# A change to a kernel

A Trainium2 kernel in raw Bass for eight cores. Each change is traced through the code before it is run; then its result is given, and at the end why.

## The inputs

From the reference program:

~~~python
kernel_name = 'mk_seq_postln_d1_jaxref_2048_57afba'
def setup_inputs(seed: int = 0):
    np.random.seed(seed)
    _w = jnp.asarray
    def _L0_attn_setup():
        import jax, jax.numpy as jnp
        import numpy as np
        B, SQ, H = (2, 2048, 2048)
        NH = 16
        HN = H // NH
        key = jax.random.key(seed)
        ks = jax.random.split(key, 6)
        query = jax.random.normal(ks[0], (B, SQ, H), dtype=jnp.float32)
        k_in = jax.random.normal(ks[1], (B, SQ, H), dtype=jnp.float32)
        v_in = jax.random.normal(ks[2], (B, SQ, H), dtype=jnp.float32)
        Wqkv = jax.random.normal(ks[3], (3 * H, H), dtype=jnp.float32) * (1.0 / np.sqrt(H))
        Wproj = jax.random.normal(ks[4], (H, H), dtype=jnp.float32) * (1.0 / np.sqrt(H))
        bproj = jnp.zeros((H,), dtype=jnp.float32)
        return {'query': query, 'key': k_in, 'value': v_in, 'Wqkv': Wqkv, 'Wproj': Wproj, 'bproj': bproj}
    _L0_attn_in = _L0_attn_setup()
    def _L0_ffn_setup():
        import jax, jax.numpy as jnp
        import numpy as np
        _FP4_LUT = jnp.array([0.0, 0.5, 1.0, 1.5, 2.0, 3.0, 4.0, 6.0, -0.0, -0.5, -1.0, -1.5, -2.0, -3.0, -4.0, -6.0], dtype=jnp.float32)
        GROUP_SIZE = 128
        EPS = 1e-06
        def _dequant_fp4(packed_i32, scales_f16, group_size):
            out_f, in_p = packed_i32.shape
            w = packed_i32.astype(jnp.uint32)
            shifts = jnp.arange(8, dtype=jnp.uint32) * 4
            nib = w[:, :, None] >> shifts & jnp.uint32(15)
            vals = _FP4_LUT[nib.astype(jnp.int32)].reshape(out_f, in_p * 8)
            s = scales_f16.astype(jnp.float32).T
            s_full = jnp.repeat(s, group_size, axis=1)
            return vals * s_full
        key = jax.random.key(seed)
        k1, k2, k3, k4, k5 = jax.random.split(key, 5)
        B, S, H, I = (4, 2048, 2048, 5632)
        x = jax.random.normal(k1, (B, S, H), dtype=jnp.float32)
        gate_up_packed = jax.random.randint(k2, (2 * I, H // 8), 0, 2147483647, dtype=jnp.int32)
        gate_up_scales = jax.random.uniform(k3, (H // GROUP_SIZE, 2 * I), dtype=jnp.float32).astype(jnp.float16)
        down_packed = jax.random.randint(k4, (H, I // 8), 0, 2147483647, dtype=jnp.int32)
        down_scales = jax.random.uniform(k5, (I // GROUP_SIZE, H), dtype=jnp.float32).astype(jnp.float16)
        return {'x': x, 'gate_up_packed': gate_up_packed, 'gate_up_scales': gate_up_scales, 'down_packed': down_packed, 'down_scales': down_scales}
    _L0_ffn_in = _L0_ffn_setup()
    _d = {
        "L0_attn_query": _L0_attn_in["query"],
        "L0_attn_key": _L0_attn_in["key"],
        "L0_attn_value": _L0_attn_in["value"],
        "L0_attn_Wqkv": _L0_attn_in["Wqkv"],
        "L0_attn_Wproj": _L0_attn_in["Wproj"],
        "L0_attn_bproj": _L0_attn_in["bproj"],
        "L0_ffn_gate_up_packed": _L0_ffn_in["gate_up_packed"],
        "L0_ffn_gate_up_scales": _L0_ffn_in["gate_up_scales"],
        "L0_ffn_down_packed": _L0_ffn_in["down_packed"],
        "L0_ffn_down_scales": _L0_ffn_in["down_scales"],
    }
    _x0 = _d["L0_attn_query"]
    _d["L0_attn_query"] = jax.random.normal(jax.random.fold_in(jax.random.key(seed), 1), (4, 4096, 2048), dtype=_x0.dtype)
    del _x0
    return _d
~~~

## The kernel

This version passes the check below. Parts that the changes do not touch are left out, as marked.

~~~python
import collections
import math
import numpy as np
import concourse.bass as bass
import concourse.mybir as mybir
from concourse.bass_utils import run_bass_kernel_spmd
F32 = mybir.dt.float32
F16 = mybir.dt.float16
BF16 = mybir.dt.bfloat16
I32 = mybir.dt.int32
U16 = mybir.dt.uint16
AF = mybir.ActivationFunctionType
AX = mybir.AxisListType
ALU = mybir.AluOpType
B, SQ, H, NH, HN, I = 4, 4096, 2048, 16, 128, 5632
TOK = SQ // 2
HC = H // 128
NORM = 1.0 / math.sqrt(HN)
SLOTS = 8
STEPS = 128
CHUNKS = 8
GROUPS = 40
GROUP_UNITS = 32
STEP_UNITS = 10
QBLOCKS = STEPS // 16
# ... lines 26 to 33 stand in the diff
PAIR_BANKS = (0, 2, 6, 4)
def group_offset(ch):
    return 6 * ch if ch <= 4 else 24 + 4 * (ch - 4)
def group_kinds(ch):
    return ("K0", "K1", "V0", "V1", "Q0", "Q1") if ch < 4 else ("K0", "K1", "V0", "V1")
def step_of(n):
    s, i = divmod(n, STEPS)
# ... lines 41 to 46 stand in the diff
def groups_done(n):
    if n < 0:
        return GROUPS
    s, i = divmod(n, STEPS)
# ... lines 51 to 53 left out
def weights_stored(u):
    return 16 * sum(1 if v < GU_OPS else 2 for v in range(u % 2, u + 1, 2))
# ... lines 56 to 58 left out
def res_slot(r):
    return 3 if r == TILES - 1 else r % 3
def down_base(ch, oc):
    return (ch * 4 + oc) * 14
# ... lines 63 to 76 stand in the diff
def pool_sems(nc, tag):
    return {**{n: nc.alloc_semaphore(tag + n) for n in POOL_ONE},
            **{n: several(nc, tag + n, k) for n, k in POOL_SEVERAL.items()}}
# ... lines 80 to 85 left out
class Mem:
    def __init__(self, nc):
        def dram(name, shape, dt, kind="Internal"):
            return nc.dram_tensor(name, shape, dt, kind=kind).ap()
        ein = "ExternalInput"
        self.d_x = dram("xc", [B, CHUNKS, 128, HC, 512], F32, ein)
        self.d_xrows = dram("xrows", [TOK, H], F32, ein)
# ... lines 93 to 99 stand in the diff
        self.d_dsc = dram("dsc", [2 * DN_UT, 128, 1024], F16, ein)
        self.d_out = dram("out", [TOK, H], F32, "ExternalOutput")
        self.d_ctx = dram("ctx_scr", [TOK, H], BF16)
        self.d_wgu = dram("wgu_scr", [GU_OPS, 128, 4096], BF16)
# ... lines 104 to 114 stand in the diff
        self.statY = [at(c0 + 544 + 96 * j, f"statY{j}", [128, 4, 6], F32) for j in range(4)]
        self.aggY = [at(c0 + 928 + 32 * j, f"aggY{j}", [128, 2], F32) for j in range(4)]
        self.msY = [at(c0 + 1056 + 32 * j, f"msY{j}", [128, 2], F32) for j in range(4)]
        self.rmsY = [at(c0 + 1184 + 32 * j, f"rmsY{j}", [128, 1], F32) for j in range(4)]
        self.aggF = [at(c0 + 1312 + 32 * j, f"aggF{j}", [128, 2], F32) for j in range(4)]
        self.rstdF = [at(c0 + 1440 + 32 * j, f"rstdF{j}", [128, 1], F32) for j in range(4)]
        r1 = 18112
# ... lines 122 to 129 stand in the diff
        r3 = r2 + 41088
        r4 = r3 + 41088
        r5 = r4 + 32768
        self.K = [at(r, f"K{j}", [128, 2, SQ], BF16) for j, r in enumerate((r2, r3))]
        self.V = [at(r + 16384, f"V{j}", [128, 32, 2, 129], BF16) for j, r in enumerate((r2, r3))]
        self.Q = [at(r + 32896, f"Q{j}", [128, 2, TOK], BF16) for j, r in enumerate((r2, r3))]
        self.xr = [at(r2 + 8192 * j, f"xr{j}", [128, H], F32) for j in range(2)]
        self.r1 = at(r2 + 16384, "r1", [128, H], F32)
        self.h1f = [at(r2 + 24576 + 8192 * j, f"h1f{j}", [128, H], F32) for j in range(2)]
        self.y = [at(r2 + 8192 * j, f"y{j}", [128, H], F32) for j in range(4)]
        self.wgu = [at(r3 + 8192 * j, f"wgu{j}", [128, 4, 4, 256], BF16) for j in range(WGU_RING)]
        self.pk = [at(r4 + 2048 * j, f"pk{j}", [128, 512], I32) for j in range(2)]
        self.sc = [at(r4 + 4096 + 2048 * j, f"sc{j}", [128, 1024], F16) for j in range(2)]
# ... lines 143 to 149 stand in the diff
        self.res = [at(r2 + 32768, "res0", [128, H], F32),
                    at(r3 + 32768, "res1", [128, H], F32),
                    at(r4 + 16384, "res2", [128, H], F32),
# ... lines 153 to 159 left out
        self.rcpx = at(r5 + 11648, "rcpx", [128, 4], F32)
        self.okb = at(r5 + 11680, "okb", [128, 1], BF16)
        self.flag = at(r5 + 11712, "flag", [128, 1], I32)
# ... lines 163 to 169 stand in the diff
        self.epsF = at(r5 + 10336, "epsF", [128, 1], F32)
        def psum(name, cols):
            return nc.alloc_psum_tensor(name, [128, cols], F32)
# ... lines 173 to 175 left out
    def bank(self, b):
        t, o = ((self.pS[0], b) if b < 2 else (self.pS[1], b - 2) if b < 4
                else (self.pC, b - 4) if b < 6 else (self.pJ[b - 6], 0))
        return t[:, o * 512:(o + 1) * 512]
    def weights(self, u):
        return self.bits[u % 2][:].bitcast(BF16)
def pe_projections(t, S, M, s):
    pair = s % 2
    for ch in range(CHUNKS):
        gc = s * CHUNKS + ch
        x = M.x[gc % 2]
        for k, kind in enumerate(group_kinds(ch)):
            g = s * GROUPS + group_offset(ch) + k
            out = M.bank(6 + g % 2)
            h = int(kind[1])
            if g >= 2:
                t.wait_ge(S.proj_evac, g - 1)
            if s == 0 and ch == 0 and kind == "V0":
                t.wait_ge(S.wv_in, 16)
            if s == 0 and ch == 0 and kind == "Q0":
                t.wait_ge(S.wq_in, 16)
            if s == 1 and ch == 0 and kind == "K0":
                t.wait_ge(S.w1_in, 48)
            if kind[0] == "V":
                for tt in range(2):
                    for hc in range(HC):
                        mm = t.matmul(out[:, tt * 256:(tt + 1) * 256],
                                      x[:, hc, (2 * h + tt) * 128:(2 * h + tt + 1) * 128],
                                      M.wq[:, pair, 1, hc, :],
                                      start=(hc == 0), stop=(hc == HC - 1), skip_group_check=True)
                        if tt == 1 and hc == HC - 1:
                            mm.then_inc(S.proj_done, 1)
                        yield 1
            else:
                part = 0 if kind[0] == "K" else 2
                for hc in range(HC):
                    if kind == "K0" and hc % 4 == 0:
                        t.wait_ge(S.x_in[(gc % 2) * 4 + hc // 4], 16 * (gc // 2 + 1))
                        if s == 0 and ch == 0:
                            t.wait_ge(S.wk_in[hc // 4], 16)
                    mm = t.matmul(out, M.wq[:, pair, part, hc, h * 128:(h + 1) * 128],
                                  x[:, hc, :], start=(hc == 0), stop=(hc == HC - 1))
                    if hc == HC - 1:
                        mm.then_inc(S.proj_done, 1)
# ... lines 220 to 225 stand in the diff
                i = ((2 * s + l) * 16 + qt) * 8 + kc
                if i >= 2:
                    t.wait_ge(S.max_read, i - 1)
# ... lines 229 to 233 left out
def pe_flag(t, S, M):
    t.wait_ge(S.ok_done, 1)
    t.matmul(M.bank(4)[:, 0:1], M.ones[:], M.okb[:], start=True, stop=True).then_inc(S.ok_sum, 1)
def pe_scores(t, S, M, n, exact):
    s, l, qc, p = step_of(n)
    if l == 0 and qc == 0 and p % 2 == 0:
        t.wait_ge(S.proj_evac, s * GROUPS + group_offset(p // 2 + 1))
    if n >= 2:
        t.wait_ge(S.exp_done, n - 1)
    for h in range(2):
        kt = 2 * p + h
        mm = t.matmul(M.pS[n % 2][:, h * 512:(h + 1) * 512],
                      M.K[s % 2][:, l, kt * 128:(kt + 1) * 128],
                      M.Q[s % 2][:, l, qc * 512:(qc + 1) * 512], start=True, stop=not exact)
        if exact:
            mm = t.matmul(M.pS[n % 2][:, h * 512:(h + 1) * 512], M.ones[0:3, :],
                          M.nrow[:, l, qc * 512:(qc + 1) * 512], start=False, stop=True)
    mm.then_inc(S.scores_done, 1)
def pe_context(t, S, M, n):
    s, l, qc, p = step_of(n)
    t.wait_ge(S.exp_done, n + 1)
    if n == 0:
        t.wait_ge(S.consts, 1)
    if p == 0 and n >= 16:
        t.wait_ge(S.ctx_evac, n // 16)
    for h in range(2):
        for qt in range(4):
            o = (qt // 2) * 512 + (qt % 2) * 129
            mm = t.matmul(M.pC[:, o:o + 129],
                          M.P[n % 3][:, h * 512 + qt * 128:h * 512 + (qt + 1) * 128],
                          M.V[s % 2][:, 2 * p + h, l, :],
                          start=(p == 0 and h == 0 and qt % 2 == 0),
# ... lines 266 to 315 stand in the diff
    if op == 0:
        t.wait_ge(S.h1t_in[ch % 2], 64 * (ch // 2 + 1))
    if op >= 4:
        t.wait_ge(S.h_done, kc - 3)
# ... lines 320 to 330 stand in the diff
                      start=(kt == 0), stop=(kt == HC - 1))
    mm.then_inc(S.gate_done, 1)
    for kt in range(HC):
        mm = t.matmul(M.bank(b + 1), w[:, kt % 4, kt // 4, 128:256], M.h1T[ch % 2][:, :, kt, :],
                      start=(kt == 0), stop=(kt == HC - 1))
    mm.then_inc(S.up_done, 1)
def pe_down(t, S, M, ch, oc):
    for ut in range(DN_UT):
        du = (ch * 4 + oc) * DN_UT + ut
        t.wait_ge(S.wd_in[du % WD_RING], 16 * (du // WD_RING + 1))
        if oc == 0:
            if ut == 0:
                t.wait_ge(S.h_done, GU_OPS * ch + 42)
            t.wait_ge(S.h_done, GU_OPS * ch + 4 * ut + 4)
# ... lines 345 to 348 left out
        for tt in range(4):
            for j in range(4):
                mm = t.matmul(M.bank((oc % 2) * 4 + tt),
# ... lines 352 to 354 left out
            if ut == DN_UT - 1 or tt == 3:
                mm.then_inc(S.down_done, 1)
def pe_down_last(t, S, M):
    first = (4 * FCH - 1) * DN_UT
    t.wait_ge(S.y_evac, 16 * (FCH - 1) + 8)
    for tt in range(4):
        for ut in range(DN_UT):
            du = first + ut
            if tt == 0 and ut < WD_RING:
                t.wait_ge(S.wd_in[du % WD_RING], 16 * (du // WD_RING + 1))
            elif tt == 0:
                t.wait_ge(S.wdx_in[ut - WD_RING], 16)
            w = M.wd[du % WD_RING] if ut < WD_RING else M.wdx[ut - WD_RING]
            for j in range(4):
                mm = t.matmul(M.bank(4 + tt), M.hffnT[:, 4 * ut + j, tt * 128:(tt + 1) * 128],
                              w[:, j, :], start=(ut == 0 and j == 0),
                              stop=(ut == DN_UT - 1 and j == 3))
        mm.then_inc(S.down_done, 1)
def pe_program(t, S, M, exact):
    for _ in pe_projections(t, S, M, 0):
        pass
    for s in range(SLOTS):
        if exact:
            pe_row_max(t, S, M, s)
        if exact or s == 0:
# ... lines 380 to 414 stand in the diff
def act_proj_evac(a, S, M, g):
    s, k = divmod(g, GROUPS)
    ch = 0
# ... lines 418 to 422 left out
    if s >= 2 and k == 0:
        a.wait_ge(S.pv_done, (s - 1) * STEPS)
    bank = M.bank(6 + g % 2)
    if kind[0] == "V":
        kt = 4 * ch + 2 * h
        out = M.V[s % 2][:, kt:kt + 2, :, 0:128]
        bank = bank.rearrange("p (t l d) -> p t l d", t=2, l=2)
    else:
        out = (M.K if kind[0] == "K" else M.Q)[s % 2][:, h, ch * 512:(ch + 1) * 512]
    a.copy(out=out, in_=bank).then_inc(S.proj_evac, 1)
def act_exp(a, S, M, n):
    a.wait_ge(S.scores_done, n + 1)
    if n >= 3:
# ... lines 436 to 460 stand in the diff
        a.wait_ge(S.h_done, kc - 1)
    a.activation(out=M.sg[kc % 2][:], in_=M.bank(PAIR_BANKS[kc % 4]), func=AF.Silu, bias=0.0,
                 scale=2.0 ** 14).then_inc(S.silu_done, 1)
def act_y_evac(a, S, M, ch, oc):
    for tt in range(4):
        last = ch == FCH - 1 and oc == 3
        a.wait_ge(S.down_done, down_base(ch, oc) + (1 if last else DN_UT) + tt)
        if oc == 0 and ch >= 1:
            a.wait_ge(S.f_part, 8 * (ch - 1) + 2 * tt + 1)
        a.copy(out=M.y[tt][:, oc * 512:(oc + 1) * 512],
               in_=M.bank((oc % 2) * 4 + tt)).then_inc(S.y_evac, 1)
def act_program(a, S, M, exact):
    a.wait_ge(S.consts, 1)
    g = 0
# ... lines 475 to 500 stand in the diff
    v.wait_ge(S.pk_in[u % 2], 32 * (u // 2 + 1))
    if u >= 2:
        v.wait_ge(S.wt_stored[u % 2], weights_stored(u - 2))
    pk = M.pk[u % 2][:]
    bits = M.bits[u % 2]
    for j in range(4):
# ... lines 507 to 510 left out
        mm = v.tensor_scalar(out=M.sgn[:, j * 512:(j + 1) * 512], in0=pk,
                             scalar1=12 - 4 * j, scalar2=0x80008000 - (1 << 32),
                             op0=ALU.logical_shift_left, op1=ALU.bitwise_and)
    mm.then_inc(S.deq_part, 1)
# ... lines 515 to 522 left out
def dve_ctx_evac(v, S, M, c):
    v.wait_ge(S.pv_done, 16 * (c + 1))
    ctx = M.pC[:].rearrange("p (b k) -> p b k", b=2)[:, :, 0:258]
    ctx = ctx.rearrange("p b (t d) -> p b t d", t=2)
    v.reciprocal(out=M.rcp[:, c], in_=ctx[:, :, :, 128]).then_inc(S.rcp_done, 1)
    if c >= 2:
        v.wait_ge(S.ctx_stored[c % 2], 16 * (c // 2))
    v.wait_ge(S.rcp_done, c + 1)
    v.tensor_tensor(out=M.ctxg[c % 2][:].rearrange("p (b t) d -> p b t d", b=2),
                    in0=ctx[:, :, :, 0:128],
                    in1=M.rcp[:, c].unsqueeze(3).to_broadcast([128, 2, 2, 128]),
                    op=ALU.mult).then_inc(S.ctx_evac, 1)
def dve_row_max(v, S, M, s):
    if s >= 1:
        v.wait_ge(S.nrow_out, 96 * s)
    for l in range(2):
        for qt in range(16):
            i = (2 * s + l) * 16 + qt
            q = M.nmq[:, l, qt, :]
            if i >= 1:
                v.wait_ge(S.nm_done, i)
            for kc in range(8):
                v.wait_ge(S.max_scores, 8 * i + kc + 1)
                v.tensor_reduce(out=M.mx[:, kc:kc + 1], in_=M.bank(6 + (8 * i + kc) % 2),
                                axis=AX.X, op=ALU.max).then_inc(S.max_read, 1)
            v.wait_ge(S.max_read, 8 * i + 8)
            v.tensor_reduce(out=M.nm[:, 0:1], in_=M.mx[:], axis=AX.X, op=ALU.max,
                            negate=True).then_inc(S.max_step, 1)
            v.wait_ge(S.max_step, 5 * i + 1)
            v.tensor_copy(out=q[:, 0:1], in_=M.nm[:, 0:1]).then_inc(S.max_step, 1)
            v.wait_ge(S.max_step, 5 * i + 2)
            v.tensor_tensor(out=M.nm[:, 1:2], in0=M.nm[:, 0:1], in1=q[:, 0:1],
                            op=ALU.subtract).then_inc(S.max_step, 1)
            v.wait_ge(S.max_step, 5 * i + 3)
            v.tensor_copy(out=q[:, 1:2], in_=M.nm[:, 1:2]).then_inc(S.max_step, 1)
            v.wait_ge(S.max_step, 5 * i + 4)
            v.tensor_tensor(out=M.nm[:, 2:3], in0=M.nm[:, 1:2], in1=q[:, 1:2],
                            op=ALU.subtract).then_inc(S.max_step, 1)
            v.wait_ge(S.max_step, 5 * i + 5)
            v.tensor_copy(out=q[:, 2:3], in_=M.nm[:, 2:3]).then_inc(S.nm_done, 1)
def dve_check(v, S, M):
    rcp = M.rcp[:].rearrange("p c a b -> p (c a b)")
    v.wait_ge(S.rcp_done, SLOTS * QBLOCKS)
    v.tensor_reduce(out=M.rcpx[:, 0:1], in_=rcp, axis=AX.X, op=ALU.max).then_inc(S.ok_part, 1)
    v.tensor_reduce(out=M.rcpx[:, 1:2], in_=rcp, axis=AX.X, op=ALU.min).then_inc(S.ok_part, 1)
    v.wait_ge(S.ok_part, 2)
    v.tensor_scalar(out=M.rcpx[:, 2:3], in0=M.rcpx[:, 0:1], scalar1=1e20, scalar2=None,
                    op0=ALU.is_le).then_inc(S.ok_part, 1)
# ... lines 571 to 590 stand in the diff
        v.wait_ge(S.h1_stored[tile % 2], 16 * (tile // 2))
        v.wait_ge(S.h1b_done, tile - 1)
    v.wait_ge(S.b_rstd, tile + 1)
    v.tensor_scalar(out=M.h1f[tile % 2][:], in0=M.r1[:], scalar1=M.aggB[tile % 2][:, 0:1],
                    scalar2=M.rstdB[tile % 2][:], op0=ALU.subtract,
                    op1=ALU.mult).then_inc(S.h1_done, 1)
def dve_h(v, S, M, kc):
    v.wait_ge(S.silu_done, kc + 1)
    v.wait_ge(S.up_done, kc + 1)
    v.tensor_tensor(out=M.hffnT[:, kc % GU_OPS, :], in0=M.sg[kc % 2][:],
                    in1=M.bank(PAIR_BANKS[kc % 4] + 1), op=ALU.mult).then_inc(S.h_done, 1)
def dve_y_stats(v, S, M, ch, oc):
    if ch >= 1 and oc == 0:
        v.wait_ge(S.f_var, 4 * ch)
    for tt in range(4):
        v.wait_ge(S.y_evac, 16 * ch + 4 * oc + tt + 1)
        bn = v.bn_stats(out=M.statY[tt][:, oc, :], in_=M.y[tt][:, oc * 512:(oc + 1) * 512])
    if oc == 3:
        bn.then_inc(S.y_stat, 1)
def dve_finish(v, S, M, ch):
# ... lines 611 to 613 left out
    for tt in range(4):
# ... lines 615 to 624 left out
    for tt in range(5):
        r = 4 * ch + tt
        if tt < 4:
# ... lines 628 to 634 left out
            for oc in range(4):
                bn = v.bn_stats(out=M.statY[tt][:, oc, :],
# ... lines 637 to 649 left out
def dve_finish_last(v, S, M):
    for tt in range(4):
# ... lines 652 to 654 left out
        v.bn_stats(out=M.statY[tt][:, 3, :],
                   in_=M.y[tt][:, 1536:2048]).then_inc(S.y_stat, 1)
# ... lines 657 to 664 left out
        v.tensor_tensor(out=M.msY[tt][:, 1:2], in0=M.msY[tt][:, 0:1], in1=M.aggY[tt][:, 1:2],
                        op=ALU.add).then_inc(S.y_ms, 1)
        v.wait_ge(S.y_rms, r + 1)
        v.wait_ge(S.res_in[res_slot(r)], 16 if r == TILES - 1 else 16 * (r // 3 + 1))
        v.scalar_tensor_tensor(out=buf[:], in0=M.y[tt][:], scalar=M.rmsY[tt][:], in1=buf[:],
                               op0=ALU.mult, op1=ALU.add).then_inc(S.f_part, 1)
        v.wait_ge(S.f_part, 2 * r + 1)
        for oc in range(4):
            bn = v.bn_stats(out=M.statY[tt][:, oc, :], in_=buf[:, oc * 512:(oc + 1) * 512])
        bn.then_inc(S.f_part, 1)
# ... lines 675 to 678 left out
        for half in range(2):
            cols = slice(1024 * half, 1024 * (half + 1))
# ... lines 681 to 684 left out
                out.then_inc(S.out_done, 1)
def dve_program(v, S, M, exact):
    for j in range(2):
# ... lines 688 to 704 stand in the diff
    finish = iter(())
    for ch in range(FCH):
        for op in range(GU_OPS):
            dve_h(v, S, M, ch * GU_OPS + op)
            next(finish, None)
        for oc in range(4 if ch + 1 < FCH else 3):
# ... lines 711 to 714 left out
def pool_x(g, S, M, gc, q):
    if gc >= 2 and q == 0:
        s, ch = divmod(gc - 2, CHUNKS)
        g.wait_ge(S.proj_done, s * GROUPS + group_offset(ch + 1))
    w, ch = divmod(gc, CHUNKS)
    w //= 2
    g.dma_start(out=M.x[gc % 2][:, 4 * q:4 * q + 4, :],
                in_=M.d_x[w, ch, :, 4 * q:4 * q + 4, :]).then_inc(S.x_in[(gc % 2) * 4 + q], 16)
def pool_bias(g, S, M, tile):
    g.wait_ge(S.xr_in[tile % 2], 16 * (tile // 2 + 1))
    g.tensor_tensor(out=M.xr[tile % 2][:], in0=M.xr[tile % 2][:], in1=M.bias[:],
                    op=ALU.add).then_inc(S.xrb_done, 1)
def pool_rstd_b(g, S, M, tile):
    g.wait_ge(S.b_var, tile + 1)
    if tile >= 2:
        g.wait_ge(S.h1_done, tile - 1)
    if tile >= 1:
        g.wait_ge(S.b_rstd, tile)
    g.tensor_scalar(out=M.epsB[:], in0=M.aggB[tile % 2][:, 1:2], scalar1=1e-5, scalar2=None,
                    op0=ALU.add).then_inc(S.b_eps, 1)
# ... lines 735 to 748 left out
def pool_rstd_f(g, S, M, r):
# ... lines 750 to 754 left out
    g.tensor_scalar(out=M.epsF[:], in0=M.aggF[r % 4][:, 1:2], scalar1=1e-5, scalar2=None,
                    op0=ALU.add).then_inc(S.f_eps, 1)
# ... lines 757 to 759 left out
def pool_res_load(g, S, M, r):
    if r == TILES - 1:
        g.wait_ge(S.up_done, FCH * GU_OPS - 3)
    elif r >= 3:
        g.wait_ge(S.out_stored[r % 3], 16 * (r // 3))
    g.dma_start(out=M.res[res_slot(r)][:],
                in_=M.d_h1[r * 128:(r + 1) * 128, :]).then_inc(S.res_in[res_slot(r)], 16)
def pool_out_store(g, S, M, r):
    g.wait_ge(S.out_done, r + 1)
    g.dma_start(out=M.d_out[r * 128:(r + 1) * 128, :],
                in_=M.res[r % 3][:]).then_inc(S.out_stored[r % 3], 16)
    if r + 3 < TILES - 1:
        pool_res_load(g, S, M, r + 3)
def pool_program(g, S, M, exact):
    for q in range(4):
        g.dma_start(out=M.wq[:, 0, 0, 4 * q:4 * q + 4, :],
                    in_=M.d_wqkv[0, 0, :, 4 * q:4 * q + 4, :]).then_inc(S.wk_in[q], 16)
        pool_x(g, S, M, 0, q)
    g.dma_start(out=M.wq[:, 0, 1, :, :], in_=M.d_wqkv[0, 1]).then_inc(S.wv_in, 16)
    g.dma_start(out=M.wq[:, 0, 2, :, :], in_=M.d_wqkv[0, 2]).then_inc(S.wq_in, 16)
    for gc in range(1, SLOTS * CHUNKS):
        for q in range(4):
            pool_x(g, S, M, gc, q)
# ... lines 783 to 802 stand in the diff
        g.wait_ge(S.h1_stored[j], 16 * (TILES // 2))
    g.wait_ge(S.h1b_done, TILES)
    for r in range(3):
        pool_res_load(g, S, M, r)
    for ch in range(FCH - 1):
        for tt in range(4):
            pool_rms(g, S, M, 4 * ch + tt)
        for tt in range(5):
# ... lines 811 to 822 left out
    g.wait_ge(S.out_done, TILES + 1)
    g.dma_start(out=M.d_out[r * 128:(r + 1) * 128, 1024:2048],
                in_=M.res[3][:, 1024:2048]).then_inc(S.out_stored[3], 16)
    for r in range(TILES - 4, TILES - 1):
        g.wait_ge(S.out_stored[r % 3], 16 * (r // 3 + 1))
    g.wait_ge(S.out_stored[3], 16)
# ... lines 829 to 835 left out
def sp_weights(y, S, M, u):
    y.wait_ge(S.deq_done, u + 1)
    if u < GU_OPS:
        y.dma_start(out=M.d_wgu[u], in_=M.weights(u)).then_inc(S.wt_stored[u % 2], 16)
    else:
        ut, half = divmod(u - GU_OPS, 2)
        w = M.weights(u).rearrange("p (j k) -> p j k", j=4)
        for oo in range(2):
            y.dma_start(out=M.d_wdn[2 * half + oo, ut],
                        in_=w[:, :, oo * 512:(oo + 1) * 512]).then_inc(S.wt_stored[u % 2], 16)
    if u + 2 < DEQ_UNITS:
        sp_codes(y, S, M, u + 2)
def sp_ctx_store(y, S, M, c):
    s, l, qc, _ = step_of(16 * c)
    n2 = head_column(s, l)
    y.wait_ge(S.ctx_evac, c + 1)
    y.dma_start(out=M.d_ctx[qc * 512:(qc + 1) * 512, n2 * 128:(n2 + 1) * 128]
                .rearrange("(q p) d -> p q d", p=128),
                in_=M.ctxg[c % 2][:]).then_inc(S.ctx_stored[c % 2], 16)
def sp_row_max(y, S, M, s):
    y.wait_ge(S.nm_done, 32 * (s + 1))
    for part in range(3):
        for l in range(2):
            y.dma_start(out=M.d_nrow[part, l].rearrange("(t p) -> p t", p=128),
                        in_=M.nmq[:, l, :, part],
                        allow_slow_non_contiguous=True).then_inc(S.nrow_out, 16)
    y.wait_ge(S.nrow_out, 96 * (s + 1))
    if s >= 1:
        y.wait_ge(S.exp_done, STEPS * s)
    y.dma_start(out=M.nrow[:], in_=M.d_nrow).then_inc(S.nrow_in, 16)
# ... lines 866 to 893 stand in the diff
    y.dma_start(out=M.wgu[kc % WGU_RING][:].rearrange("p j u o -> p (j u o)"),
                in_=M.d_wgu[kc % GU_OPS]).then_inc(S.wgu_in[kc % WGU_RING], 16)
def sp_wd_load(y, S, M, du):
    if du >= WD_RING:
        oc, ut = divmod(du - WD_RING, DN_UT)
        y.wait_ge(S.down_done, 14 * oc + (ut + 1 if ut < DN_UT - 1 else 14))
    elif du == 0:
        y.wait_ge(S.oc_done, 4 * TILES)
    oc, ut = divmod(du % (4 * DN_UT), DN_UT)
    y.dma_start(out=M.wd[du % WD_RING][:], in_=M.d_wdn[oc, ut]).then_inc(S.wd_in[du % WD_RING], 16)
def sp_program(y, S, M, exact):
    if not exact:
# ... lines 906 to 944 stand in the diff
            if kc < FCH * GU_OPS:
                sp_wgu_load(y, S, M, kc)
            if op == 10 and ch + 1 < FCH:
# ... lines 948 to 951 left out
            if op == 34 and ch == FCH - 1:
                y.wait_ge(S.up_done, (FCH - 1) * GU_OPS)
                for j in range(2):
                    y.dma_start(out=M.wdx[j][:],
                                in_=M.d_wdn[3, WD_RING + j]).then_inc(S.wdx_in[j], 16)
# ... lines 957 to 961 left out
    y.wait_ge(S.out_done, TILES)
# ... lines 963 to 972 left out
    M = Mem(nc)
    S, S2, clear = make_sems(nc)
# ... lines 975 to 1015 left out
def host_inputs(inputs):
# ... lines 1017 to 1031 left out
    gss = spread_scales(gus).transpose(2, 0, 1)
    gsc = gate_up(gss.reshape(2, 11, 128, 4, 4, 128))
    def down(rows):
        return np.ascontiguousarray(rows.transpose(2, 0, 3, 1).reshape(2 * DN_UT, 128, 1024))
# ... lines 1036 to 1042 stand in the diff
        heads = wqkv[a::4]
        wc = heads.reshape(2, 2, 3, 128, HC, 128)[:, :, [1, 2, 0]].transpose(0, 2, 5, 4, 1, 3)
        in_maps.append({
            "xc": x_half[half],
            "xrows": np.ascontiguousarray(x[a, half * TOK:(half + 1) * TOK, :]),
# ... lines 1048 to 1054 stand in the diff
            "dsc": dsc,
        })
    return in_maps
# ... lines 1058 to 1066 left out
~~~

## The check

Each version is built for the chip and then run in the instruction-level simulator with its race detector on. The run must end, and the outputs must be finite and agree with the reference within bounds. A version can fail by a data race, a semaphore race, a deadlock, NaN or inf, wrong values, a read of memory that it has not written, or a refusal by the build. The simulator fills memory that was never written with NaN and refuses most reads of bytes that still belong to an earlier tile.

## Change 1, to the kernel above

~~~diff
--- before.py
+++ after.py
@@ -26,8 +26,10 @@
 GU_OPS = I // 128
 DN_UT = I // 512
 DEQ_UNITS = GU_OPS + 2 * DN_UT
-DEQ_TWICE = DEQ_UNITS - 7 * QBLOCKS
+DEQ_TWICE = 13
 TILES = TOK // 128
+OC_FIRST = 38
+CTXT_RING = 4
 FCH = 4
 WGU_RING = 4
 WD_RING = 9
@@ -41,6 +43,8 @@
     if s < SLOTS - 1:
         return s, i // 64, (i // 16) % 4, i % 16
     return s, (i // 16) % 2, i // 32, i % 16
+def oc_groups_done(i):
+    return max(0, STEP_UNITS * (i + 1 - OC_FIRST) // GROUP_UNITS)
 def head_column(s, l):
     w, p = divmod(s, 2)
     return w * 4 + 2 * p + l
@@ -63,14 +67,13 @@
 ONE = """
     consts proj_done proj_evac scores_done exp_done pv_done rcp_done ctx_evac deq_part deq_done
     max_scores max_read max_step nm_done nrow_out nrow_in ok_part ok_done ok_sum flag_done
-    xrb_done t_done t_evac oc_done oc_evac b_stat b_var b_eps b_rstd h1_done h1b_done ht_done ht_evac
+    xrb_done oc_done oc_evac b_stat b_var b_eps b_rstd h1_done h1b_done
     gate_done up_done silu_done h_done down_done y_evac y_stat y_ms y_eps y_rms f_part f_var f_eps
     f_rstd out_done out_half
 """.split()
-SEVERAL = {"ctx_stored": 2, "pk_in": 2, "wt_stored": 2, "ctxt_in": 2, "xr_in": 2, "h1_stored": 2,
-           "ht_stored": 2, "h1t_in": 2, "wgu_in": WGU_RING, "wd_in": WD_RING, "wdx_in": 2}
-POOL_ONE = "ident_in bias_in wv_in wq_in w1_in".split()
-POOL_SEVERAL = {"x_in": 8, "wk_in": 4, "wp_in": 4, "res_in": 4, "out_stored": 4}
+SEVERAL = {"ctx_stored": 2, "pk_in": 2, "wt_stored": 2, "ctxt_in": CTXT_RING, "xr_in": 2, "h1b_stored": 2, "h1t_in": 2, "wgu_in": WGU_RING, "wd_in": WD_RING, "wdx_in": 2}
+POOL_ONE = "bias_in wv_in wq_in w1_in".split()
+POOL_SEVERAL = {"x_in": 8, "wk_in": 4, "wp_in": 4, "h1_stored": 2, "res_in": 4, "out_stored": 4}
 Sems = collections.namedtuple("Sems", [*ONE, *SEVERAL, *POOL_ONE, *POOL_SEVERAL])
 def several(nc, name, k):
     return tuple(nc.alloc_semaphore(f"{name}{j}") for j in range(k))
@@ -93,7 +96,6 @@
         self.d_wqkv = dram("wqkvc", [2, 3, 128, HC, 256], F32, ein)
         self.d_wp = dram("wpc", [4, 128, HC, 512], F32, ein)
         self.d_bias = dram("bproj", [1, H], F32, ein)
-        self.d_ident = dram("ident", [128, 128], F32, ein)
         self.d_gpk = dram("gpk", [GU_OPS, 128, 1024], U16, ein)
         self.d_gsc = dram("gsc", [GU_OPS, 128, 1024], F16, ein)
         self.d_dpk = dram("dpk", [2 * DN_UT, 128, 1024], U16, ein)
@@ -104,11 +106,10 @@
         self.d_wdn = dram("wdn_scr", [4, DN_UT, 128, 4, 512], BF16)
         self.d_nrow = dram("nrow_scr", [3, 2, TOK], BF16)
         self.d_h1 = dram("h1_scr", [TOK, H], F32)
-        self.d_h1T = dram("h1T_scr", [TILES, 128, H], BF16)
+        self.d_h1b = dram("h1b_scr", [TOK, H], BF16)
         def at(offset, name, shape, dt):
             return nc.alloc_sbuf_tensor_at(name, shape, dt, offset=offset)
         c0 = 16512
-        self.ident = at(c0, "ident_bf", [128, 128], BF16)
         self.statB = at(c0 + 320, "statB", [128, 4, 6], F32)
         self.aggB = [at(c0 + 416 + 32 * j, f"aggB{j}", [128, 2], F32) for j in range(2)]
         self.rstdB = [at(c0 + 480 + 32 * j, f"rstdB{j}", [128, 1], F32) for j in range(2)]
@@ -122,8 +123,8 @@
         self.wq = at(r1, "wq", [128, 2, 3, HC, 256], BF16)
         self.x = [at(r1 + 49152 + 16384 * j, f"x{j}", [128, HC, 512], BF16) for j in range(2)]
         self.wp = at(r1, "wp", [128, HC, H], BF16)
-        self.ctx_t = [at(r1 + 65536 + 4096 * j, f"ctx_t{j}", [128, H], BF16) for j in range(2)]
-        self.ctxT = [at(r1 + 73728 + 4096 * j, f"ctxT{j}", [128, HC, 128], BF16) for j in range(2)]
+        self.ctxT = [at(r1 + 65536 + 4096 * j, f"ctxT{j}", [128, HC, 128], BF16)
+                     for j in range(CTXT_RING)]
         self.hffnT = at(r1, "hffnT", [128, GU_OPS, 512], BF16)
         self.wd = [at(r1 + 45056 + 4096 * j, f"wd{j}", [128, 4, 512], BF16) for j in range(WD_RING)]
         r2 = r1 + 81920
@@ -143,7 +144,6 @@
         self.bits = [at(r4 + 8192 + 8192 * j, f"bits{j}", [128, 2048], I32) for j in range(2)]
         self.sgn = at(r4 + 24576, "sgn", [128, 2048], I32)
         self.h1b = [at(r4 + 4096 * j, f"h1b{j}", [128, H], BF16) for j in range(2)]
-        self.hTst = [at(r4 + 8192 + 4096 * j, f"hTst{j}", [128, HC, 128], BF16) for j in range(2)]
         self.bias = at(r4 + 16384, "bias", [128, H], F32)
         self.h1T = [at(r4 + 24576, "h1T0", [128, 4, HC, 128], BF16),
                     at(r4, "h1T1", [128, 4, HC, 128], BF16)]
@@ -163,7 +163,7 @@
         self.mx = at(r5 + 11744, "mx", [128, 8], F32)
         self.nm = at(r5 + 11776, "nm", [128, 4], F32)
         self.nmq = at(r5 + 11808, "nmq", [128, 2, 16, 3], BF16)
-        self.nrow = at(r4, "nrow", [3, 2, TOK], BF16)
+        self.nrow = at(r4 + 8192, "nrow", [3, 2, TOK], BF16)
         self.powB = at(r5 + 10240, "powB", [128, 1], F32)
         self.epsB = at(r5 + 10272, "epsB", [128, 1], F32)
         self.epsY = at(r5 + 10304, "epsY", [128, 1], F32)
@@ -220,6 +220,7 @@
                     yield 2
 def pe_row_max(t, S, M, s):
     t.wait_ge(S.proj_evac, GROUPS * (s + 1))
+    t.wait_ge(S.consts, 1)
     for l in range(2):
         for qt in range(16):
             for kc in range(8):
@@ -266,50 +267,25 @@
                           stop=(p == 15 and h == 1),
                           skip_group_check=True)
     mm.then_inc(S.pv_done, 1)
-def pe_ctx_transpose(t, S, M, tile):
-    t.wait_ge(S.ctxt_in[tile % 2], 16 * (tile // 2 + 1))
-    if tile == 0:
-        t.wait_ge(S.ident_in, 16)
-    for b in range(2):
-        if tile == 0:
-            t.wait_ge(S.proj_evac, SLOTS * GROUPS)
-        else:
-            t.wait_ge(S.t_evac, 2 * (tile - 1) + b + 1)
-        out = M.bank(6 + b).bitcast(BF16)
-        for g in range(8):
-            mm = t.transpose(out[:, g * 128:(g + 1) * 128],
-                             M.ctx_t[tile % 2][:, (b * 8 + g) * 128:(b * 8 + g + 1) * 128],
-                             M.ident[:])
-        mm.then_inc(S.t_done, 1)
-def pe_out_proj(t, S, M, tile, oc):
-    if tile == 0:
-        t.wait_ge(S.wp_in[oc], 16)
-        t.wait_ge(S.exp_done, SLOTS * STEPS)
-    else:
-        t.wait_ge(S.oc_evac, 4 * (tile - 1) + oc + 1)
-    if oc == 0:
-        t.wait_ge(S.t_evac, 2 * tile + 2)
-    for hc in range(HC):
-        mm = t.matmul(M.bank(oc), M.ctxT[tile % 2][:, hc, :],
-                      M.wp[:, hc, oc * 512:(oc + 1) * 512],
-                      start=(hc == 0), stop=(hc == HC - 1))
-    mm.then_inc(S.oc_done, 1)
-def pe_h1_transpose(t, S, M, tile, exact):
-    t.wait_ge(S.h1b_done, tile + 1)
-    if tile == 0 and not exact:
-        t.wait_ge(S.flag_done, 1)
-    for b in range(2):
-        if tile == 0:
-            t.wait_ge(S.ctx_evac, SLOTS * QBLOCKS)
-        else:
-            t.wait_ge(S.ht_evac, 2 * (tile - 1) + b + 1)
-        out = M.bank(4 + b).bitcast(BF16)
-        for g in range(8):
-            ut, j = divmod(b * 8 + g, 4)
-            mm = t.transpose(out[:, g * 128:(g + 1) * 128],
-                             M.h1b[tile % 2][:, 512 * ut + j:512 * (ut + 1):4], M.ident[:])
-        mm.then_inc(S.ht_done, 1)
-def pe_gate_up(t, S, M, ch, op):
+def pe_out_proj(t, S, M):
+    for tile in range(TILES):
+        t.wait_ge(S.ctxt_in[tile % CTXT_RING], 16 * (tile // CTXT_RING + 1))
+        for oc in range(4):
+            q = 4 * tile + oc
+            if q < 2:
+                t.wait_ge(S.proj_evac, SLOTS * GROUPS)
+            else:
+                t.wait_ge(S.oc_evac, q - 1)
+            if tile == 0:
+                t.wait_ge(S.wp_in[oc], 16)
+            for hc in range(HC):
+                mm = t.matmul(M.bank(6 + q % 2), M.ctxT[tile % CTXT_RING][:, hc, :],
+                              M.wp[:, hc, oc * 512:(oc + 1) * 512],
+                              start=(hc == 0), stop=(hc == HC - 1))
+                if hc == HC - 1:
+                    mm.then_inc(S.oc_done, 1)
+                yield 2
+def pe_gate_up(t, S, M, ch, op, exact):
     kc = ch * GU_OPS + op
     b = PAIR_BANKS[kc % 4]
     t.wait_ge(S.wgu_in[kc % WGU_RING], 16 * (kc // WGU_RING + 1))
@@ -320,11 +296,13 @@
     elif ch >= 1:
         t.wait_ge(S.y_evac, 16 * (ch - 1) + (12 if op < 2 else 16))
     elif op == 0:
+        t.wait_ge(S.exp_done, SLOTS * STEPS)
+    elif op == 2:
         t.wait_ge(S.oc_evac, 4 * TILES)
-    elif op == 2:
-        t.wait_ge(S.t_evac, 2 * TILES)
     elif op == 3:
-        t.wait_ge(S.ht_evac, 2 * TILES)
+        t.wait_ge(S.ctx_evac, SLOTS * QBLOCKS)
+        if not exact:
+            t.wait_ge(S.flag_done, 1)
     w = M.wgu[kc % WGU_RING]
     for kt in range(HC):
         mm = t.matmul(M.bank(b), w[:, kt % 4, kt // 4, 0:128], M.h1T[ch % 2][:, :, kt, :],
@@ -380,35 +358,22 @@
             pe_scores(t, S, M, s * STEPS, exact)
             pe_scores(t, S, M, s * STEPS + 1, exact)
         ahead = (s + 1) * STEPS if exact else SLOTS * STEPS
-        proj = pe_projections(t, S, M, s + 1) if s + 1 < SLOTS else iter(())
+        last = s == SLOTS - 1
+        fill = pe_out_proj(t, S, M) if last else pe_projections(t, S, M, s + 1)
         spent = 0
         for i in range(STEPS):
             n = s * STEPS + i
             if n + 2 < ahead:
                 pe_scores(t, S, M, n + 2, exact)
-            while spent < STEP_UNITS * (i + 1):
-                cost = next(proj, None)
-                if cost is None:
-                    break
-                spent += cost
+            while spent < STEP_UNITS * (i + 1 - (OC_FIRST if last else 0)):
+                spent += next(fill)
             pe_context(t, S, M, n)
-    pe_ctx_transpose(t, S, M, 0)
-    for tile in range(TILES):
-        pe_out_proj(t, S, M, tile, 0)
-        pe_out_proj(t, S, M, tile, 1)
-        if tile == 0 and not exact:
+    for k, _ in enumerate(fill):
+        if k == 31 and not exact:
             pe_flag(t, S, M)
-        if tile + 1 < TILES:
-            pe_ctx_transpose(t, S, M, tile + 1)
-        pe_out_proj(t, S, M, tile, 2)
-        pe_out_proj(t, S, M, tile, 3)
-        if tile >= 1:
-            pe_h1_transpose(t, S, M, tile - 1, exact)
     for ch in range(FCH):
         for op in range(GU_OPS):
-            pe_gate_up(t, S, M, ch, op)
-            if ch == 0 and op == 1:
-                pe_h1_transpose(t, S, M, TILES - 1, exact)
+            pe_gate_up(t, S, M, ch, op, exact)
         for oc in range(4 if ch + 1 < FCH else 3):
             pe_down(t, S, M, ch, oc)
     pe_down_last(t, S, M)
@@ -436,25 +401,16 @@
         a.wait_ge(S.pv_done, n - 2)
     a.activation(out=M.P[n % 3][:], in_=M.pS[n % 2][:], func=AF.Exp, bias=0.0,
                  scale=NORM).then_inc(S.exp_done, 1)
-def act_ctx_transposed(a, S, M, tile):
-    for b in range(2):
-        a.wait_ge(S.t_done, 2 * tile + b + 1)
-        a.copy(out=M.ctxT[tile % 2][:, b * 8:(b + 1) * 8, :],
-               in_=M.bank(6 + b).bitcast(BF16).rearrange("p (g o) -> p g o", o=128)
-               ).then_inc(S.t_evac, 1)
 def act_h1_cast(a, S, M, tile):
     a.wait_ge(S.h1_done, tile + 1)
     if tile >= 2:
-        a.wait_ge(S.ht_done, 2 * (tile - 1))
-    a.copy(out=M.h1b[tile % 2][:], in_=M.h1f[tile % 2][:]).then_inc(S.h1b_done, 1)
-def act_h1_transposed(a, S, M, tile):
-    if tile >= 2:
-        a.wait_ge(S.ht_stored[tile % 2], 16 * (tile // 2))
-    for b in range(2):
-        a.wait_ge(S.ht_done, 2 * tile + b + 1)
-        a.copy(out=M.hTst[tile % 2][:, b * 8:(b + 1) * 8, :],
-               in_=M.bank(4 + b).bitcast(BF16).rearrange("p (g o) -> p g o", o=128)
-               ).then_inc(S.ht_evac, 1)
+        a.wait_ge(S.h1b_stored[tile % 2], 16 * (tile // 2))
+    a.copy(out=M.h1b[tile % 2][:].rearrange("t (u j p) -> t u j p", u=4, j=4),
+           in_=M.h1f[tile % 2][:].rearrange("t (u p j) -> t u j p", u=4, j=4)
+           ).then_inc(S.h1b_done, 1)
+    a.wait_ge(S.h1b_done, tile + 1)
+    a.dma_start(out=M.d_h1b[tile * 128:(tile + 1) * 128, :],
+                in_=M.h1b[tile % 2][:]).then_inc(S.h1b_stored[tile % 2], 16)
 def act_silu(a, S, M, kc):
     a.wait_ge(S.gate_done, kc + 1)
     if kc >= 2:
@@ -475,26 +431,22 @@
     while g < GROUPS:
         act_proj_evac(a, S, M, g)
         g += 1
+    tile = 0
     for n in range(SLOTS * STEPS):
         act_exp(a, S, M, n)
         last = n % STEPS == STEPS - 1
         while g < groups_done(n if exact and last else n - 1):
             act_proj_evac(a, S, M, g)
             g += 1
-    act_ctx_transposed(a, S, M, 0)
-    for tile in range(TILES):
-        if tile >= 1:
-            act_h1_cast(a, S, M, tile - 1)
-        if tile + 1 < TILES:
-            act_ctx_transposed(a, S, M, tile + 1)
-        if tile >= 1:
-            act_h1_transposed(a, S, M, tile - 1)
-    act_h1_cast(a, S, M, TILES - 1)
+        if n >= (SLOTS - 1) * STEPS and 4 * (tile + 1) <= oc_groups_done(n % STEPS - 5):
+            act_h1_cast(a, S, M, tile)
+            tile += 1
+    while tile < TILES:
+        act_h1_cast(a, S, M, tile)
+        tile += 1
     for ch in range(FCH):
         for op in range(GU_OPS):
             act_silu(a, S, M, ch * GU_OPS + op)
-            if ch == 0 and op == 1:
-                act_h1_transposed(a, S, M, TILES - 1)
         for oc in range(4):
             act_y_evac(a, S, M, ch, oc)
 def dve_dequant(v, S, M, u):
@@ -571,20 +523,22 @@
     v.wait_ge(S.ok_part, 3)
     v.tensor_scalar(out=M.okb[:], in0=M.rcpx[:, 1:2], scalar1=1e-20, scalar2=M.rcpx[:, 2:3],
                     op0=ALU.is_ge, op1=ALU.mult).then_inc(S.ok_done, 1)
-def dve_post_norm(v, S, M, tile):
-    v.wait_ge(S.xrb_done, tile + 1)
-    if tile >= 1:
-        v.wait_ge(S.b_var, tile)
-        v.wait_ge(S.h1_done, tile)
-    for oc in range(4):
-        cols = slice(oc * 512, (oc + 1) * 512)
-        v.wait_ge(S.oc_done, 4 * tile + oc + 1)
-        v.tensor_tensor(out=M.r1[:, cols], in0=M.bank(oc), in1=M.xr[tile % 2][:, cols],
-                        op=ALU.add).then_inc(S.oc_evac, 1)
-        v.wait_ge(S.oc_evac, 4 * tile + oc + 1)
-        bn = v.bn_stats(out=M.statB[:, oc, :], in_=M.r1[:, cols])
-    bn.then_inc(S.b_stat, 1)
-    v.wait_ge(S.b_stat, tile + 1)
+def dve_post_norm(v, S, M, q):
+    tile, oc = divmod(q, 4)
+    if oc == 0:
+        v.wait_ge(S.xrb_done, tile + 1)
+        if tile >= 1:
+            v.wait_ge(S.b_var, tile)
+            v.wait_ge(S.h1_done, tile)
+    cols = slice(oc * 512, (oc + 1) * 512)
+    v.wait_ge(S.oc_done, q + 1)
+    v.tensor_tensor(out=M.r1[:, cols], in0=M.bank(6 + q % 2), in1=M.xr[tile % 2][:, cols],
+                    op=ALU.add).then_inc(S.oc_evac, 1)
+    v.wait_ge(S.oc_evac, q + 1)
+    v.bn_stats(out=M.statB[:, oc, :], in_=M.r1[:, cols]).then_inc(S.b_stat, 1)
+    if oc < 3:
+        return
+    v.wait_ge(S.b_stat, q + 1)
     v.bn_aggr(out=M.aggB[tile % 2][:],
               in_=M.statB[:].rearrange("p a b -> p (a b)")).then_inc(S.b_var, 1)
     if tile >= 2:
@@ -688,17 +642,29 @@
         v.memset(M.V[j][:, :, :, 128:129], 1.0)
     v.memset(M.ones[:], 1.0)
     v.memset(M.powB[:], -0.5).then_inc(S.consts, 1)
-    for c in range(SLOTS * QBLOCKS):
+    for c in range(SLOTS * QBLOCKS - QBLOCKS):
         if exact and c % QBLOCKS == 0:
             dve_row_max(v, S, M, c // QBLOCKS)
         dve_ctx_evac(v, S, M, c)
         for u in () if exact else dequant_units(c):
             dve_dequant(v, S, M, u)
+    if exact:
+        dve_row_max(v, S, M, SLOTS - 1)
+    q = 0
+    for i in range(STEPS):
+        if i % 16 == 15:
+            dve_ctx_evac(v, S, M, (SLOTS - 1) * QBLOCKS + i // 16)
+        while q < oc_groups_done(i):
+            dve_post_norm(v, S, M, q)
+            q += 1
     if not exact:
         dve_check(v, S, M)
-    for tile in range(TILES):
-        dve_post_norm(v, S, M, tile)
-        if tile == 0 and not exact:
+    flagged = exact
+    while q < 4 * TILES:
+        dve_post_norm(v, S, M, q)
+        q += 1
+        if q % 4 == 0 and not flagged:
+            flagged = True
             v.wait_ge(S.ok_sum, 1)
             v.tensor_scalar(out=M.flag[:], in0=M.bank(4)[:, 0:1], scalar1=127.5, scalar2=None,
                             op0=ALU.is_lt).then_inc(S.flag_done, 1)
@@ -783,20 +749,21 @@
         if 2 <= gc <= 4:
             g.dma_start(out=M.wq[:, 1, gc - 2, :, :],
                         in_=M.d_wqkv[1, gc - 2]).then_inc(S.w1_in, 16)
-        if gc == CHUNKS:
-            g.dma_start(out=M.ident[:], in_=M.d_ident).then_inc(S.ident_in, 16)
+    for j in () if exact else range(2):
+        g.wait_ge(S.wt_stored[j], weights_stored(DEQ_UNITS - 2 + j))
+    g.dma_start(out=M.bias[:], in_=M.d_bias.to_broadcast([128, H])).then_inc(S.bias_in, 16)
     g.wait_ge(S.proj_done, SLOTS * GROUPS)
     for oc in range(4):
         g.dma_start(out=M.wp[:, :, oc * 512:(oc + 1) * 512],
                     in_=M.d_wp[oc]).then_inc(S.wp_in[oc], 16)
-    for j in () if exact else range(2):
-        g.wait_ge(S.wt_stored[j], weights_stored(DEQ_UNITS - 2 + j))
-    g.dma_start(out=M.bias[:], in_=M.d_bias.to_broadcast([128, H])).then_inc(S.bias_in, 16)
     g.wait_ge(S.bias_in, 16)
     pool_bias(g, S, M, 0)
     pool_bias(g, S, M, 1)
     for tile in range(TILES):
         pool_rstd_b(g, S, M, tile)
+        g.wait_ge(S.h1_done, tile + 1)
+        g.dma_start(out=M.d_h1[tile * 128:(tile + 1) * 128, :],
+                    in_=M.h1f[tile % 2][:]).then_inc(S.h1_stored[tile % 2], 16)
         if tile + 2 < TILES:
             pool_bias(g, S, M, tile + 2)
     for j in range(2):
@@ -866,28 +833,26 @@
 def sp_ctx_load(y, S, M, tile):
     for j in range(2):
         y.wait_ge(S.ctx_stored[j], 16 * (29 + tile // 4))
-    if tile >= 2:
-        y.wait_ge(S.t_done, 2 * (tile - 1))
-    y.dma_start(out=M.ctx_t[tile % 2][:],
-                in_=M.d_ctx[tile * 128:(tile + 1) * 128, :]).then_inc(S.ctxt_in[tile % 2], 16)
+    if tile >= CTXT_RING:
+        y.wait_ge(S.oc_done, 4 * (tile - CTXT_RING + 1))
+    y.dma_start_transpose(out=M.ctxT[tile % CTXT_RING][:],
+                          in_=M.d_ctx[tile * 128:(tile + 1) * 128, :]
+                          ).then_inc(S.ctxt_in[tile % CTXT_RING], 16)
 def sp_xr_load(y, S, M, tile):
     if tile >= 2:
         y.wait_ge(S.oc_evac, 4 * (tile - 1))
     y.dma_start(out=M.xr[tile % 2][:],
                 in_=M.d_xrows[tile * 128:(tile + 1) * 128, :]).then_inc(S.xr_in[tile % 2], 16)
-def sp_h1t_store(y, S, M, tile):
-    y.wait_ge(S.ht_evac, 2 * tile + 2)
-    y.dma_start(out=M.d_h1T[tile],
-                in_=M.hTst[tile % 2][:].rearrange("p k t -> p (k t)")
-                ).then_inc(S.ht_stored[tile % 2], 16)
 def sp_h1t_load(y, S, M, ch):
     if ch >= 2:
         y.wait_ge(S.up_done, GU_OPS * (ch - 1))
     for j in range(2):
-        y.wait_ge(S.ht_stored[j], 32 if ch == 0 else 16 * (TILES // 2))
+        y.wait_ge(S.h1b_stored[j], 32 if ch == 0 else 16 * (TILES // 2))
     for tt in range(4):
-        y.dma_start(out=M.h1T[ch % 2][:, tt, :, :].rearrange("p k t -> p (k t)"),
-                    in_=M.d_h1T[4 * ch + tt]).then_inc(S.h1t_in[ch % 2], 16)
+        tile = 4 * ch + tt
+        y.dma_start_transpose(out=M.h1T[ch % 2][:, tt, :, :],
+                              in_=M.d_h1b[tile * 128:(tile + 1) * 128, :]
+                              ).then_inc(S.h1t_in[ch % 2], 16)
 def sp_wgu_load(y, S, M, kc):
     if kc >= WGU_RING:
         y.wait_ge(S.up_done, kc - WGU_RING + 1)
@@ -906,39 +871,40 @@
         y.wait_ge(S.proj_done, group_offset(7))
         sp_codes(y, S, M, 0)
         sp_codes(y, S, M, 1)
-    for c in range(SLOTS * QBLOCKS):
+    for c in range(SLOTS * QBLOCKS - QBLOCKS):
         if exact and c % QBLOCKS == 0:
             sp_row_max(y, S, M, c // QBLOCKS)
         sp_ctx_store(y, S, M, c)
         for u in () if exact else dequant_units(c):
             sp_weights(y, S, M, u)
-        if c == 58:
-            y.wait_ge(S.pv_done, 7 * STEPS)
-            sp_xr_load(y, S, M, 0)
-            sp_xr_load(y, S, M, 1)
-        if c == 60:
+    if exact:
+        sp_row_max(y, S, M, SLOTS - 1)
+    y.wait_ge(S.pv_done, (SLOTS - 1) * STEPS)
+    sp_xr_load(y, S, M, 0)
+    sp_xr_load(y, S, M, 1)
+    loaded = 0
+    for i in range(STEPS):
+        if i % 16 == 15:
+            sp_ctx_store(y, S, M, (SLOTS - 1) * QBLOCKS + i // 16)
+        if i == OC_FIRST - 3:
             y.wait_ge(S.proj_done, SLOTS * GROUPS)
-            sp_ctx_load(y, S, M, 0)
-            sp_ctx_load(y, S, M, 1)
+            for tile in range(CTXT_RING):
+                sp_ctx_load(y, S, M, tile)
+        if 4 * (loaded + 1) <= oc_groups_done(i - 2):
+            sp_ctx_load(y, S, M, loaded + CTXT_RING)
+            sp_xr_load(y, S, M, loaded + 2)
+            loaded += 1
     y.wait_ge(S.pv_done, SLOTS * STEPS)
     for kc in range(WGU_RING):
         sp_wgu_load(y, S, M, kc)
-    sp_ctx_load(y, S, M, 2)
-    for tile in range(TILES):
-        if tile + 3 < TILES:
-            sp_ctx_load(y, S, M, tile + 3)
-        if tile + 2 < TILES:
-            sp_xr_load(y, S, M, tile + 2)
-        y.wait_ge(S.h1_done, tile + 1)
-        y.dma_start(out=M.d_h1[tile * 128:(tile + 1) * 128, :],
-                    in_=M.h1f[tile % 2][:]).then_inc(S.h1_stored[tile % 2], 16)
-        if tile >= 1:
-            sp_h1t_store(y, S, M, tile - 1)
-        if tile == 6:
-            for j in range(2):
-                y.wait_ge(S.ctx_stored[j], 16 * (SLOTS * QBLOCKS // 2))
-            sp_h1t_load(y, S, M, 0)
-    sp_h1t_store(y, S, M, TILES - 1)
+    for j in range(2):
+        y.wait_ge(S.ctx_stored[j], 16 * (SLOTS * QBLOCKS // 2))
+    sp_h1t_load(y, S, M, 0)
+    while loaded + 2 < TILES:
+        if loaded + CTXT_RING < TILES:
+            sp_ctx_load(y, S, M, loaded + CTXT_RING)
+        sp_xr_load(y, S, M, loaded + 2)
+        loaded += 1
     for ch in range(FCH):
         for op in range(GU_OPS):
             kc = ch * GU_OPS + op + WGU_RING
@@ -1036,7 +1002,6 @@
     dpk = down(dnp.reshape(2, 1024, DN_UT, 128))
     dss = spread_scales(dns).transpose(2, 0, 1)
     dsc = down(dss.reshape(2, 1024, DN_UT, 128))
-    ident = np.eye(128, dtype=np.float32)
     in_maps = []
     for c in range(8):
         a, half = divmod(c, 2)
@@ -1048,7 +1013,6 @@
             "wqkvc": np.ascontiguousarray(wc.reshape(2, 3, 128, HC, 256)),
             "wpc": wpc,
             "bproj": bproj,
-            "ident": ident,
             "gpk": gpk,
             "gsc": gsc,
             "dpk": dpk,
~~~

### Trace

1. The hunks, in order.
- Constants: `DEQ_TWICE` goes from 10 to 13; new `OC_FIRST = 38`, `CTXT_RING = 4`, `oc_groups_done`.
- Semaphores: t/ht ones removed; `ctxt_in` has four; `h1b_stored` is new; `h1_stored` moves to the Pool set.
- Mem: the identity, `ctx_t`, `hTst` and `d_h1T` go; `d_h1b` comes; `ctxT` is four buffers at r1+65536; `nrow` moves to r4+8192.
- PE: transposes removed; `pe_out_proj` is a generator on banks 6 and 7 that fills the last slot; `pe_gate_up` waits change; `pe_row_max` waits for `consts`.
- ACT: a permuting cast and a store into `d_h1b`, interleaved with the exps.
- DVE: `dve_post_norm` goes per group, interleaved with the last slot's context evacuations.
- Pool: the bias load comes earlier; `h1` stores move here.
- - SP: transposing loads of ctx, interleaved with the last slot, and of h1b, after it.

2. Is the permutation right? The old transpose of block (ut, j) took `h1b[:, 512*ut + j : 512*(ut+1) : 4]`, column 512u+4p+j. The cast reads `"t (u p j) -> t u j p"`, so position 512u+128j+p holds column 512u+4p+j. Transposed block kt=4u+j puts that on partition p. Same layout as before.

3. Are the transposes legal? `dma_start_transpose` is issued only by SP, with bf16 from DRAM into SBUF and 128 rows. The Trainium skill (DMA: Bandwidth & Descriptors) limits the plain transpose to HWDGE, 2-byte types and an SBUF destination, and asks for two transposing streams to be kept apart. Only one stream transposes here; the ACT store of h1b is a plain copy. Nothing found.

4. SBUF overlaps.
- ctxT covers r1+65536 to r1+81920, formerly x[1]. SP waits `proj_done >= SLOTS * GROUPS` (320) at i=35 before the first load, so PE has finished reading x[1].
- nrow is 2·2048·2 = 8192 bytes, r4+8192 to r4+16384; h1b ends at r4+8192 and bias starts at r4+16384. Disjoint.
- bias lies on bits[1]; the Pool waits `wt_stored` for the last two units first.
- xr, r1 and h1f lie in r2, the even slot's buffers. SP waits `pv_done >= 7*128`, and slot 7 uses r3. Closed.
- h1T[0] runs 8192 bytes into r5. Its load follows `pv_done >= 1024` and all `ctx_stored`. What occupies those bytes is partly in left-out lines.

5. PSUM. Groups q use bank 6+q%2. q<2 waits `proj_evac >= 320`, later ones `oc_evac >= q-1`, which releases group q-2's bank. Gate/up op 0 takes banks 0,1 after all exps; op 2 takes 6,7 after `oc_evac >= 64`; op 3 takes 4,5 after `ctx_evac >= 64` and the flag. Covered.

6. Dequantisation: 66 units; 13 doubles give 13+53 = 66, ending within 53 blocks if the function keeps its shape. Its body is left out. The 56-block loops on both DVE and SP hold 53.

7. PE fill pace in slot 7. `while spent < STEP_UNITS * (i + 1 - 38)`: each matmul costs 2, a group 32, a tile 128. At i=38 the bound is 10, so tile 0 starts. At i=49 it is 120. At i=50 it is 130, so after 128 the next `next(fill)` enters tile 4, which runs `t.wait_ge(S.ctxt_in[0], 32)` before its first matmul. This is before `pe_context` of step 50.

8. What does the tile 4 load need? `sp_ctx_load` waits, for both j, `ctx_stored[j] >= 16 * (29 + tile // 4)`. For tile 0 to 3 that is 464. Odd blocks c=1,3,...,57 number 29, and c=57 is stored at i=31, ahead of i=35. The first four loads therefore go through. For tile 4 the value is 480 on both. Even: c=58, stored at i=47, makes 30. Odd: the thirtieth is c=59.

9. When is c=59 stored? `if i % 16 == 15: sp_ctx_store(y, S, M, 56 + i // 16)`: c=59 comes at i=63. It waits `ctx_evac >= 60`, which waits `pv_done >= 16*60 = 960`, that is, `pe_context` of n=959, i=63 of slot 7. The data agree with the semaphore: in slot 7 `step_of` gives l=(i//16)%2 and qc=i//32, so rows 512 to 1023 (tiles 4 to 7) are finished for the second head only after i=63.

10. So PE at i=50 stands before `pe_context(50)` and waits for a transposed load that depends on `pe_context(63)` on the same queue. Could the load come from elsewhere? `ctxt_in[0]` is raised only by `sp_ctx_load`: tile 0 gives 16, tile 4 gives 32. No other source exists.

11. SP's own side: `4 * (loaded + 1) <= oc_groups_done(i - 2)` with loaded=0 needs 10*(i-39)//32 >= 4. i=51 gives 120//32=3, i=52 gives 130//32=4. At i=52 SP blocks on `ctx_stored[1] >= 480` while 464 is the most issued; the store that would raise it is SP's own at i=63. That is a second closed cycle, on one in-order queue, whatever PE does.

12. Could the count be one too low, say if c=58 and c=59 share parity? 58 is even and 59 odd, so semaphore 1 gets only 57 and earlier before i=63: 29·16 = 464. The shortfall of 16 stands.

13. Remaining places, briefly. DVE per-group `b_stat` now rises every group and is waited at q+1: consistent. Each `h1b_stored` semaphore has at most one store in flight, since the cast waits for the preceding one. The Pool's h1 store waits `h1_done`, and DVE waits `h1_stored` before reusing h1f. The ACT cast trails by five steps; at i=55 (180//32=5, tile 0) it would be satisfiable, so it adds no cycle of its own.

14. Weighing. Data paths and buffers checked close, with the riskiest overlap at h1T[0] held by `pv_done` and `ctx_stored`. The stop in steps 7 to 11 is independent of timing: PE sticks at step 50 and SP at step 52 of the last slot, each needing work later in its own stream. No schedule avoids it, and no printed access ahead of it looks racy. The forecast is a deadlock.

Verdict before the run: it deadlocks (chance of passing: 3 in 100).

### Result

The version deadlocked.

~~~text
DeadlockException: Deadlock detected!
simulate(): machine quiescent with 5 timeline(s) still parked — deadlock:
  Core 0: SP waits for an instruction of its own.
  The program has branches, so an instruction said to be still to come may never run.
  Core 0: SP is stuck at I-636 (EventSemaphore, just before kernel.py:838): ctx_stored1 (Sem146) is 464 and must be >= 480. SP I-642 (DMACopy, kernel.py:819) would add 16, but comes 6 instructions after this wait, on the same engine; 34 more instructions would add to it.
  Core 0: PE is stuck at I-42732 (EventSemaphore, just before kernel.py:246): exp_done (Sem104) is 965 and must be >= 966. ACT I-6024 (Activation, kernel.py:402) would add 1, but comes 6 instructions after I-6018, where ACT is stuck; 1082 more instructions would add to it.
  Core 0: DVE is stuck at I-12670 (EventSemaphore, just before kernel.py:548): b_rstd (Sem126) is 1 and must be >= 2. PL I-90260 (TensorTensor, kernel.py:702) would add 1, but comes 6 instructions after I-90254, where PL is stuck; 30 more instructions would add to it.
  Core 0: PL is stuck at I-90254 (EventSemaphore, just before kernel.py:691): xr_in0 (Sem155) is 16 and must be >= 32. SP I-640 (DMACopy, kernel.py:844) would add 16, but comes 4 instructions after I-636, where SP is stuck; 14 more instructions would add to it.
  Core 0: ACT is stuck at I-6018 (EventSemaphore, just before kernel.py:408): h1_done (Sem127) is 1 and must be >= 2. DVE I-12671 (TensorScalarPtr, kernel.py:548) would add 1, but comes 1 instruction after I-12670, where DVE is stuck; 30 more instructions would add to it.
~~~

## Why change 1 failed

Another version passed the same check. Against the failing version:

~~~diff
--- before.py
+++ after.py
@@ -423,6 +423,8 @@
         a.wait_ge(S.down_done, down_base(ch, oc) + (1 if last else DN_UT) + tt)
         if oc == 0 and ch >= 1:
             a.wait_ge(S.f_part, 8 * (ch - 1) + 2 * tt + 1)
+        if oc == 0 and ch == 0 and tt == 3:
+            a.wait_ge(S.h1_stored[0], 16 * (TILES // 2))
         a.copy(out=M.y[tt][:, oc * 512:(oc + 1) * 512],
                in_=M.bank((oc % 2) * 4 + tt)).then_inc(S.y_evac, 1)
 def act_program(a, S, M, exact):
@@ -882,29 +884,34 @@
     y.wait_ge(S.pv_done, (SLOTS - 1) * STEPS)
     sp_xr_load(y, S, M, 0)
     sp_xr_load(y, S, M, 1)
-    loaded = 0
+    xr = ctxt = 0
     for i in range(STEPS):
         if i % 16 == 15:
             sp_ctx_store(y, S, M, (SLOTS - 1) * QBLOCKS + i // 16)
         if i == OC_FIRST - 3:
             y.wait_ge(S.proj_done, SLOTS * GROUPS)
-            for tile in range(CTXT_RING):
-                sp_ctx_load(y, S, M, tile)
-        if 4 * (loaded + 1) <= oc_groups_done(i - 2):
-            sp_ctx_load(y, S, M, loaded + CTXT_RING)
-            sp_xr_load(y, S, M, loaded + 2)
-            loaded += 1
+            while ctxt < CTXT_RING:
+                sp_ctx_load(y, S, M, ctxt)
+                ctxt += 1
+        if 4 * (xr + 1) <= oc_groups_done(i - 2):
+            sp_xr_load(y, S, M, xr + 2)
+            xr += 1
+        while ctxt - CTXT_RING < xr and 32 * (ctxt // 4 + 1) <= i:
+            sp_ctx_load(y, S, M, ctxt)
+            ctxt += 1
     y.wait_ge(S.pv_done, SLOTS * STEPS)
     for kc in range(WGU_RING):
         sp_wgu_load(y, S, M, kc)
     for j in range(2):
         y.wait_ge(S.ctx_stored[j], 16 * (SLOTS * QBLOCKS // 2))
-    sp_h1t_load(y, S, M, 0)
-    while loaded + 2 < TILES:
-        if loaded + CTXT_RING < TILES:
-            sp_ctx_load(y, S, M, loaded + CTXT_RING)
-        sp_xr_load(y, S, M, loaded + 2)
-        loaded += 1
+    while xr + 2 < TILES:
+        if xr == TILES // 2:
+            sp_h1t_load(y, S, M, 0)
+        while ctxt < TILES and ctxt - CTXT_RING <= xr:
+            sp_ctx_load(y, S, M, ctxt)
+            ctxt += 1
+        sp_xr_load(y, S, M, xr + 2)
+        xr += 1
     for ch in range(FCH):
         for op in range(GU_OPS):
             kc = ch * GU_OPS + op + WGU_RING
~~~

SP waits for its own later store. Tile 4's `sp_ctx_load` waits on both semaphores for `16 * (29 + tile // 4)` = 480. Odd blocks 1 to 57 give `ctx_stored1` only 29·16 = 464; block 59, the thirtieth, is stored at i = 63. But `if 4 * (loaded + 1) <= oc_groups_done(i - 2)` first holds at i = 52, since 130//32 = 4, so SP stops there, ahead of that store on its own queue. This is the reported "464 and must be >= 480".

The others follow. `sp_xr_load` of tile 2 stands behind the blocked load, so Pool lacks `xr_in0` 32, DVE lacks `b_rstd` 2, and ACT stops in the cast of tile 1 after the exp of i = 68 (`exp_done` 896 + 69 = 965), which starves PE.

The repair gives `xr` its own count and gates the ctx loads by `32 * (ctxt // 4 + 1) <= i`: tile 4 comes at i = 64 at the earliest, after the store. That cures the cycle. The repair also moves `sp_h1t_load` of chunk 0 later and makes ACT wait for `h1_stored[0]` before it writes `y[3]`; neither touches the reported wait. The passing kernel loaded tile 4 only after every block's store was issued. The rule follows from the code and message: a wait cannot be met by a later instruction of the same in-order stream. A chip would hang too: the Trainium skill's page on debugging hangs names unsatisfiable waits.

The trace in hindsight. The forecast was right, and step 11 decided it. Steps 8, 9 and 12 have the right counts.

Step 7 is false: "after 128 the next `next(fill)` enters tile 4". It enters tile 1, which waits `ctxt_in[1]` for 16, already loaded. Tile 4 comes after 4·128 = 512 units, at i = 89, where the bound is 520.

Step 10 is therefore false: "PE at i=50 stands before `pe_context(50)`"; so is step 14's "PE sticks at step 50", and the cycle that step 11 calls "second" is the only one of the two that exists. The message has PE waiting for `exp_done` 966, at i = 69.

Step 13 is false in "180//32=5": at i = 55 it is 130//32 = 4. It tested only tile 0's cast; tile 1's, due at i = 68, is where ACT parked as a consequence.

Step 6 rested on a left-out body. Step 14's "Data paths and buffers checked close" claims too much: step 4 never compared `y[3]` with `h1f[0]`, both at r2+24576, and in the printed code only the Pool waits for the last `h1_stored[0]`. The repair adds that wait on ACT; the deadlock came first, so this run does not test it.

To carry over. When loads and stores on one in-order queue are interleaved by a step formula, compute for each load the first step at which it is issued and check that every store its wait counts is issued earlier on that queue. Count ring slots separately from tiles when finding a consumer's first wait on a reused slot.
